# Pairing of attention score groups for row-sum weights and gather, and a new placement of the transposes and MLP output matmuls across the PSUM pools

A Trainium2 kernel in Tile, reviewed for correctness before it was run.

## The reference

~~~python
import numpy as np
import jax
import jax.numpy as jnp
def _softmax(x, axis=-1):
    return jax.nn.softmax(x, axis=axis)
def _gelu(x):
    return jax.nn.gelu(x, approximate=True)
def _silu(x):
    return jax.nn.silu(x)
def _sigmoid(x):
    return jax.nn.sigmoid(x)
def _layernorm(x, axis=-1, eps=1e-05):
    m = jnp.mean(x, axis=axis, keepdims=True)
    v = jnp.var(x, axis=axis, keepdims=True)
    return (x - m) / jnp.sqrt(v + eps)
def _scatter_add(tgt, idx, src, axis=0):
    return tgt.at[idx].add(src)
def _segment_sum(src, seg, n):
    return jax.ops.segment_sum(src, seg, n)
kernel_name = 'mk_seq_preln_d1_jaxref_r8_0c1830'
def setup_inputs(seed: int=0):
    np.random.seed(seed)
    _w = jnp.asarray
    def _L0_attn_setup():
        import jax, jax.numpy as jnp
        import numpy as np
        D, B, L, E, H, F = (6, 4, 256, 128, 16, 512)
        DH = E // H
        DECAY = 16.0
        CSCALE = 1.0
        EPS = 1e-05
        def _ln(x, w, b):
            m = jnp.mean(x, axis=-1, keepdims=True)
            v = jnp.mean(jnp.square(x - m), axis=-1, keepdims=True)
            return (x - m) * jax.lax.rsqrt(v + EPS) * w + b
        key = jax.random.key(seed)
        ks = jax.random.split(key, 10)
        s = 0.02
        f32 = jnp.float32
        return {'x': jax.random.normal(ks[0], (B, L, E), f32), 'Wq': jax.random.normal(ks[1], (D, E, E), f32) * s, 'Wk': jax.random.normal(ks[2], (D, E, E), f32) * s, 'bq': jnp.zeros((D, E), f32), 'bk': jnp.zeros((D, E), f32), 'ln1_w': jnp.ones((D, E), f32), 'ln1_b': jnp.zeros((D, E), f32), 'ln2_w': jnp.ones((D, E), f32), 'ln2_b': jnp.zeros((D, E), f32), 'ln3_w': jnp.ones((D, E), f32), 'ln3_b': jnp.zeros((D, E), f32), 'W1': jax.random.normal(ks[3], (D, F, E), f32) * s, 'b1': jnp.zeros((D, F), f32), 'W2': jax.random.normal(ks[4], (D, E, F), f32) * s, 'b2': jnp.zeros((D, E), f32)}
    _L0_attn_in = _L0_attn_setup()
    def _L0_ffn_setup():
        import jax, jax.numpy as jnp
        import numpy as np
        D_IN, D_HID = (128, 512)
        def _ternary(key, shape):
            return jax.random.randint(key, shape, -1, 2).astype(jnp.float32)
        def _tlin(x, w, s):
            return jnp.einsum('bsi,oi->bso', x, w) * s
        key = jax.random.key(seed)
        ks = jax.random.split(key, 12)
        inv = lambda fan: 1.0 / np.sqrt(fan).astype(np.float32)
        return {'x': jax.random.normal(ks[0], (4, 256, D_IN), dtype=jnp.float32), 'w1_w': _ternary(ks[1], (D_HID, D_IN)), 'w1_s': jax.random.uniform(ks[2], (D_HID,), dtype=jnp.float32) * inv(D_IN), 'w2_w': _ternary(ks[3], (D_HID, D_IN)), 'w2_s': jax.random.uniform(ks[4], (D_HID,), dtype=jnp.float32) * inv(D_IN), 'h1_w': _ternary(ks[5], (D_HID, D_HID)), 'h1_s': jax.random.uniform(ks[6], (D_HID,), dtype=jnp.float32) * inv(D_HID), 'h2_w': _ternary(ks[7], (D_HID, D_HID)), 'h2_s': jax.random.uniform(ks[8], (D_HID,), dtype=jnp.float32) * inv(D_HID), 'w3_w': _ternary(ks[9], (D_IN, D_HID)), 'w3_s': jax.random.uniform(ks[10], (D_IN,), dtype=jnp.float32) * inv(D_HID)}
    _L0_ffn_in = _L0_ffn_setup()
    _d = {'L0_attn_x': _L0_attn_in['x'], 'L0_attn_Wq': _L0_attn_in['Wq'], 'L0_attn_Wk': _L0_attn_in['Wk'], 'L0_attn_bq': _L0_attn_in['bq'], 'L0_attn_bk': _L0_attn_in['bk'], 'L0_attn_ln1_w': _L0_attn_in['ln1_w'], 'L0_attn_ln1_b': _L0_attn_in['ln1_b'], 'L0_attn_ln2_w': _L0_attn_in['ln2_w'], 'L0_attn_ln2_b': _L0_attn_in['ln2_b'], 'L0_attn_ln3_w': _L0_attn_in['ln3_w'], 'L0_attn_ln3_b': _L0_attn_in['ln3_b'], 'L0_attn_W1': _L0_attn_in['W1'], 'L0_attn_b1': _L0_attn_in['b1'], 'L0_attn_W2': _L0_attn_in['W2'], 'L0_attn_b2': _L0_attn_in['b2'], 'L0_ffn_w1_w': _L0_ffn_in['w1_w'], 'L0_ffn_w1_s': _L0_ffn_in['w1_s'], 'L0_ffn_w2_w': _L0_ffn_in['w2_w'], 'L0_ffn_w2_s': _L0_ffn_in['w2_s'], 'L0_ffn_h1_w': _L0_ffn_in['h1_w'], 'L0_ffn_h1_s': _L0_ffn_in['h1_s'], 'L0_ffn_h2_w': _L0_ffn_in['h2_w'], 'L0_ffn_h2_s': _L0_ffn_in['h2_s'], 'L0_ffn_w3_w': _L0_ffn_in['w3_w'], 'L0_ffn_w3_s': _L0_ffn_in['w3_s']}
    _x0 = _d['L0_attn_x']
    _d['L0_attn_x'] = jax.random.normal(jax.random.fold_in(jax.random.key(seed), 1), (8, 512, 128), dtype=_x0.dtype)
    del _x0
    return _d
def reference(L0_attn_x, L0_attn_Wq, L0_attn_Wk, L0_attn_bq, L0_attn_bk, L0_attn_ln1_w, L0_attn_ln1_b, L0_attn_ln2_w, L0_attn_ln2_b, L0_attn_ln3_w, L0_attn_ln3_b, L0_attn_W1, L0_attn_b1, L0_attn_W2, L0_attn_b2, L0_ffn_w1_w, L0_ffn_w1_s, L0_ffn_w2_w, L0_ffn_w2_s, L0_ffn_h1_w, L0_ffn_h1_s, L0_ffn_h2_w, L0_ffn_h2_s, L0_ffn_w3_w, L0_ffn_w3_s):
    def _L0_attn_ref(x, Wq, Wk, bq, bk, ln1_w, ln1_b, ln2_w, ln2_b, ln3_w, ln3_b, W1, b1, W2, b2):
        import jax, jax.numpy as jnp
        import numpy as np
        D, B, L, E, H, F = (6, 4, 256, 128, 16, 512)
        DH = E // H
        DECAY = 16.0
        CSCALE = 1.0
        EPS = 1e-05
        def _ln(x, w, b):
            m = jnp.mean(x, axis=-1, keepdims=True)
            v = jnp.mean(jnp.square(x - m), axis=-1, keepdims=True)
            return (x - m) * jax.lax.rsqrt(v + EPS) * w + b
        seq = x.shape[1]
        pos = jnp.arange(seq)
        rel = jnp.exp(-jnp.abs(pos[:, None] - pos[None, :]).astype(x.dtype) / DECAY)
        inv_sqrt_d = 1.0 / np.sqrt(DH)
        def layer(h, p):
            wq, wk, bq_, bk_, l1w, l1b, l2w, l2b, l3w, l3b, w1, b1_, w2, b2_ = p
            bh, sl, _ = h.shape
            q = (h @ wq.T + bq_).reshape(bh, sl, H, DH)
            k = (h @ wk.T + bk_).reshape(bh, sl, H, DH)
            scores = jnp.einsum('blhd,bmhd->bhlm', q, k) * inv_sqrt_d
            w_avg = jax.nn.softmax(scores, axis=-1).mean(axis=1)
            new_w = jax.nn.softmax(CSCALE * w_avg + rel[None], axis=-1)
            sa = jnp.einsum('blm,bme->ble', new_w, h)
            h1 = _ln(h + sa, l1w, l1b)
            h2 = _ln(h1, l2w, l2b)
            ff = jax.nn.relu(h2 @ w1.T + b1_) @ w2.T + b2_
            return (_ln(h2 + ff, l3w, l3b), None)
        out, _ = jax.lax.scan(layer, x, (Wq, Wk, bq, bk, ln1_w, ln1_b, ln2_w, ln2_b, ln3_w, ln3_b, W1, b1, W2, b2))
        return out
    def _L0_ffn_ref(x, w1_w, w1_s, w2_w, w2_s, h1_w, h1_s, h2_w, h2_s, w3_w, w3_s):
        import jax, jax.numpy as jnp
        import numpy as np
        D_IN, D_HID = (128, 512)
        def _ternary(key, shape):
            return jax.random.randint(key, shape, -1, 2).astype(jnp.float32)
        def _tlin(x, w, s):
            return jnp.einsum('bsi,oi->bso', x, w) * s
        h = jax.nn.silu(_tlin(x, w1_w, w1_s)) * _tlin(x, w2_w, w2_s)
        h = jax.nn.gelu(_tlin(h, h1_w, h1_s), approximate=False)
        h = jax.nn.gelu(_tlin(h, h2_w, h2_s), approximate=False)
        return _tlin(h, w3_w, w3_s)
    x = L0_attn_x
    x = x + _L0_attn_ref(_layernorm(x, axis=-1), L0_attn_Wq, L0_attn_Wk, L0_attn_bq, L0_attn_bk, L0_attn_ln1_w, L0_attn_ln1_b, L0_attn_ln2_w, L0_attn_ln2_b, L0_attn_ln3_w, L0_attn_ln3_b, L0_attn_W1, L0_attn_b1, L0_attn_W2, L0_attn_b2)
    x = x + _L0_ffn_ref(_layernorm(x, axis=-1), L0_ffn_w1_w, L0_ffn_w1_s, L0_ffn_w2_w, L0_ffn_w2_s, L0_ffn_h1_w, L0_ffn_h1_s, L0_ffn_h2_w, L0_ffn_h2_s, L0_ffn_w3_w, L0_ffn_w3_s)
    return x
_drawn_inputs = setup_inputs
def setup_inputs(seed=0):
    import zlib
    import numpy as np
    out = dict(_drawn_inputs(seed))
    spreads = {'L0_attn_bq': (0.0, 0.1),
     'L0_attn_bk': (0.0, 0.1),
     'L0_attn_ln1_w': (1.0, 0.2),
     'L0_attn_ln1_b': (0.0, 0.1),
     'L0_attn_ln2_w': (1.0, 0.2),
     'L0_attn_ln2_b': (0.0, 0.1),
     'L0_attn_ln3_w': (1.0, 0.2),
     'L0_attn_ln3_b': (0.0, 0.1),
     'L0_attn_b1': (0.0, 0.1),
     'L0_attn_b2': (0.0, 0.1)}
    factors = {}
    for name, (base, spread) in spreads.items():
        noise = np.random.default_rng([zlib.crc32(name.encode()), seed]).standard_normal(out[name].shape)
        drawn = base * np.exp(spread * noise) if base else spread * noise
        out[name] = jnp.asarray(drawn.astype(out[name].dtype))
    for name, factor in factors.items():
        out[name] = (out[name] * factor).astype(out[name].dtype)
    return out
~~~

## The kernel before

This version passed the check below.

~~~python
import math
from contextlib import ExitStack
import concourse.bass as bass
import concourse.tile as tile
from concourse import mybir
from concourse.masks import make_identity
from concourse._compat import with_exitstack
F32 = mybir.dt.float32
F32R = mybir.dt.float32r
I32 = mybir.dt.int32
AF = mybir.ActivationFunctionType
ALU = mybir.AluOpType
AX = mybir.AxisListType
PSUM = bass.MemoryType.PSUM
P = 128
H = 16
STRIPS = 4
PER_STRIP = H // STRIPS
QB = 32
DECAY = 16.0
EPS = 1e-5
LOW12 = -(1 << 12)
ROWS = ["ln1_w", "ln1_b", "ln2_w", "ln2_b", "ln3_w", "ln3_b", "b2"]
@with_exitstack
def attn_stack_then_ffn(ctx: ExitStack, tc: tile.TileContext, a: dict, out: bass.AP):
    nc = tc.nc
    ctx.enter_context(tc.manual_schedule())
    x = a["x"]
    B, L, E = x.shape
    D = a["bq_col"].shape[1]
    F = a["w1t"].shape[2]
    HID = a["f_w1t"].shape[1]
    assert E == P and L == 512
    LC = L // P
    FC = F // P
    HC = HID // P
    NB = P // QB
    ISD = 1.0 / math.sqrt(E // H)
    EW = E + 4
    const = ctx.enter_context(tc.tile_pool(name="const", bufs=1))
    wts = ctx.enter_context(tc.tile_pool(name="wts", bufs=1))
    state = ctx.enter_context(tc.tile_pool(name="state", bufs=1))
    proj = ctx.enter_context(tc.tile_pool(name="proj", bufs=2))
    epool = ctx.enter_context(tc.tile_pool(name="e", bufs=4))
    work = ctx.enter_context(tc.tile_pool(name="work", bufs=2))
    small = ctx.enter_context(tc.tile_pool(name="small", bufs=6))
    ps_big = ctx.enter_context(tc.tile_pool(name="ps_big", bufs=6, space=PSUM))
    ps_fix = ctx.enter_context(tc.tile_pool(name="ps_fix", bufs=1, space=PSUM))
    ps_one = ctx.enter_context(tc.tile_pool(name="ps_one", bufs=1, space=PSUM))
    ident = const.tile([P, P], F32, name="ident")
    make_identity(nc, ident)
    one_head = const.tile([P, PER_STRIP], F32, name="one_head")
    nc.vector.tensor_reduce(
        one_head, ident.rearrange("p (i j d) -> p j i d", i=STRIPS, j=PER_STRIP), AX.XY, ALU.add
    )
    mask = const.tile([P, PER_STRIP, QB], F32, name="mask")
    nc.vector.tensor_copy(mask, one_head.unsqueeze(2).to_broadcast([P, PER_STRIP, QB]))
    pick = const.tile([P, QB], F32, name="pick")
    nc.vector.tensor_reduce(
        pick, ident.rearrange("p (j l) -> p l j", j=PER_STRIP), AX.X, ALU.add
    )
    neg_half = const.tile([P, LC], F32, name="neg_half")
    nc.vector.memset(neg_half, -0.5)
    eps = const.tile([P, LC], F32, name="eps")
    nc.vector.memset(eps, EPS)
    decay = const.tile([P, 2 * LC - 1, P], F32, name="decay")
    nc.gpsimd.iota(
        decay, pattern=[[P, 2 * LC - 1], [-1, P]], base=-(LC - 1) * P, channel_multiplier=1,
        allow_small_or_imprecise_dtypes=True,
    )
    nc.scalar.activation(decay, decay, AF.Abs)
    nc.scalar.activation(decay, decay, AF.Exp, scale=-1.0 / DECAY)
    nc.scalar.activation(decay, decay, AF.Exp)
    hs = []
    for b in range(B):
        hs.append(state.tile([P, LC, EW], F32, tag=f"h{b}", name=f"h{b}"))
        nc.vector.memset(hs[b][:, :, E : E + 1], 1.0)
    x_in = {}
    def load_x(b, n):
        t = state.tile([P, LC, E], F32, tag="x", name=f"x_{n}", bufs=3)
        nc.sync.dma_start(t, x[b].rearrange("(c p) e -> p c e", p=P))
        return t
    for b in range(2):
        x_in[b] = load_x(b, f"in{b}")
    lay = {}
    def load_layer(d):
        qk = wts.tile([P, 2, E], F32, tag="wqk", name=f"wqk_{d}", bufs=2)
        nc.sync.dma_start(qk, a["wqk"][d].rearrange("t e o -> e t o"))
        w1 = wts.tile([P, F], F32, tag="w1", name=f"w1_{d}", bufs=2)
        nc.sync.dma_start(w1, a["w1t"][d])
        w2 = wts.tile([P, FC, E], F32, tag="w2", name=f"w2_{d}", bufs=2)
        nc.sync.dma_start(w2, a["w2t"][d].rearrange("(c p) e -> p c e", p=P))
        r = wts.tile([P, len(ROWS), E], F32, tag="rows", name=f"rows_{d}", bufs=2)
        nc.sync.dma_start(
            r.rearrange("p k e -> p (k e)"),
            a["rows"][d].rearrange("k e -> (k e)").partition_broadcast(P),
        )
        rows = {name: r[:, k, :] for k, name in enumerate(ROWS)}
        lay[d] = (qk, w1, w2, rows)
    cols = {}
    for name, shape in (
        ("bq_col", [P, D]), ("bk_col", [P, D]), ("b1_col", [P, D * FC]),
        ("ln2w_col", [P, D]), ("ln2b_col", [P, D]), ("f_w1s_col", [P, HC]),
        ("f_w2s_col", [P, HC]), ("f_h1s_col", [P, HC]), ("f_h2s_col", [P, HC]),
    ):
        cols[name] = wts.tile(shape, F32, tag=name, name=name)
        nc.scalar.dma_start(cols[name], a[name])
    load_layer(0)
    fw1 = wts.tile([P, HID], F32, name="fw1")
    fw2 = wts.tile([P, HID], F32, name="fw2")
    fh1 = wts.tile([P, HC, HID], F32, name="fh1")
    fh2 = wts.tile([P, HC, HID], F32, name="fh2")
    fw3 = wts.tile([P, HC, E], F32, name="fw3")
    fw3s = wts.tile([P, E], F32, name="fw3s")
    def load_ffn():
        nc.sync.dma_start(fw3, a["f_w3t"].rearrange("(c p) o -> p c o", p=P))
        nc.sync.dma_start(fw3s, a["f_w3s"].partition_broadcast(P))
    low = state.tile([P, 2 + 2 * HC], I32, name="low")
    low_row = state.tile([1, P], I32, name="low_row")
    low_any = state.tile([1, 1], I32, name="low_any")
    staged = {}
    def load_square(k):
        name, c = ("f_w1t", "f_w2t", "f_h1t", "f_h2t")[k if k < 2 else 2 + (k - 2) // HC], (k - 2) % HC
        t = staged[k] = state.tile([P, HID], F32, tag="x", name=f"square_{k}", bufs=3)
        nc.sync.dma_start(t, a[name] if k < 2 else a[name][c * P : (c + 1) * P, :])
        nc.sync.dma_start(
            (fw1, fw2)[k] if k < 2 else (fh1, fh2)[(k - 2) // HC][:, c, :], t
        )
    def low_bits(k):
        t = staged.pop(k)
        nc.vector.tensor_scalar(
            t.bitcast(I32), t.bitcast(I32), ~LOW12, None, ALU.bitwise_and
        )
        nc.vector.tensor_reduce(low[:, k : k + 1], t.bitcast(I32), AX.X, ALU.max)
    def low_bits_row():
        most = state.tile([P, 1], I32, name="low_most")
        nc.vector.tensor_reduce(most, low, AX.X, ALU.max)
        nc.sync.dma_start(low_row, most)
    def low_bits_end():
        nc.vector.tensor_reduce(low_any, low_row, AX.X, ALU.max)
    bqs = wts.tile([P, D], F32, name="bqs")
    acc = ps_fix.tile([P, L], F32, name="acc")
    def one(shape, n):
        return ps_one.tile(shape, F32, tag="one", name=n)
    def ring(shape, n):
        return ps_big.tile(shape, F32, tag="big", name=n)
    def row(t):
        return t.unsqueeze(1).to_broadcast([P, LC, E])
    class Norm:
        def __init__(self, src, dst, n):
            self.src, self.dst = src, dst
            self.n = n
            self.st = small.tile([P, LC, 6], F32, tag="st", name=f"st_{n}")
        def stats(self, lo, hi):
            for c in range(lo, hi):
                nc.vector.bn_stats(self.st[:, c, :], self.src[:, c, :])
        def aggregate(self):
            self.mv = small.tile([P, LC, 2], F32, tag="mv", name=f"mv_{self.n}")
            self.rs = small.tile([P, LC], F32, tag="rs", name=f"rs_{self.n}")
            for c in range(LC):
                nc.vector.bn_aggr(self.mv[:, c, :], self.st[:, c, :])
            nc.gpsimd.tensor_tensor(self.rs, self.mv[:, :, 1], eps, ALU.add)
            nc.gpsimd.tensor_tensor(self.rs, self.rs, neg_half, ALU.pow)
        def centre(self):
            nc.gpsimd.tensor_tensor(
                self.dst, self.src, self.mv[:, :, 0:1].to_broadcast([P, LC, E]), ALU.subtract
            )
        def scale(self):
            nc.gpsimd.tensor_tensor(
                self.dst, self.dst, self.rs.unsqueeze(2).to_broadcast([P, LC, E]), ALU.mult
            )
    def transpose(pt, src):
        for c in range(LC):
            nc.tensor.transpose(pt[:, c * P : (c + 1) * P], src[:, c, :], ident)
    def transposed(src, n):
        pt = one([P, L], f"pt_{n}")
        transpose(pt, src)
        return pt
    units = [(d, b) for d in range(D) for b in range(B)]
    U = len(units)
    PAIRS = LC * STRIPS * 2
    def tile_behind(unit, name, shape, bufs):
        last = {"z3": "m0", "uT": "m1"}
        tag, bufs = (last[name], 1) if unit.u == U - 1 else (name, bufs)
        return work.tile(shape, F32, tag=tag, name=f"{name}_{unit.n}", bufs=bufs)
    class Unit:
        def __init__(self, u):
            self.u = u
            self.d, self.b = units[u]
            self.n = f"{self.d}_{self.b}"
            self.h = hs[self.b]
            self.stacks = {}
        def norm_in(self):
            self.ln = Norm(x_in.pop(self.b), self.h[:, :, 0:E], f"in{self.b}")
        def turn_h(self, pt):
            transpose(pt, self.h[:, :, 0:E])
            self.hT = work.tile([P, L], F32, tag="hT", name=f"hT_{self.n}")
            return lambda: nc.scalar.copy(self.hT, pt)
        def project_k(self):
            d = self.d
            pk = one([P, L], f"pk_{self.n}")
            self.kT = work.tile([P, L], F32, tag="kT", name=f"kT_{self.n}", bufs=1)
            nc.tensor.matmul(pk, lay[d][0][:, 1, :], self.hT, start=True, stop=True)
            return lambda: nc.scalar.activation(
                self.kT, pk, AF.Identity, bias=cols["bk_col"][:, d : d + 1]
            )
        def project_q(self):
            d = self.d
            pq = one([P, L], f"pq_{self.n}")
            self.qT = work.tile([P, L], F32, tag="qT", name=f"qT_{self.n}", bufs=1)
            nc.tensor.matmul(pq, lay[d][0][:, 0, :], self.hT, start=True, stop=True)
            return lambda: nc.scalar.activation(
                self.qT, pq, AF.Identity, bias=bqs[:, d : d + 1], scale=ISD
            )
        def split(self, t, w):
            hi = work.tile([P, L], F32, tag=f"hi{w}", name=f"hi{w}_{self.n}", bufs=1)
            lo = work.tile([P, L], F32, tag=f"lo{w}", name=f"lo{w}_{self.n}", bufs=1)
            nc.vector.tensor_scalar(hi.bitcast(I32), t.bitcast(I32), LOW12, None, ALU.bitwise_and)
            nc.gpsimd.tensor_tensor(lo, t, hi, ALU.subtract)
            return hi, lo
        def split_k(self):
            self.kparts = self.split(self.kT, "k")
        def split_q(self):
            self.qparts = self.split(self.qT, "q")
        def stack_k(self):
            self.ks = proj.tile([P, STRIPS, L], F32, tag="ks", name=f"ks_{self.n}")
            for c in range(4):
                for i in range(STRIPS):
                    (nc.scalar if self.u == 0 and c % 2 else nc.sync).dma_start(
                        self.ks[32 * c : 32 * c + 32, i, :],
                        self.kparts[c % 2][32 * i : 32 * i + 32, :],
                    )
        def mask_q(self, two, k, lc):
            key = two, k
            if self.u == 0 and two == 0:
                pool, tag = (work, f"m{k}") if lc == 0 else (epool, "e")
                self.stacks[key] = pool.tile(
                    [P, 2, NB, PER_STRIP, QB], F32, tag=tag, name=f"m{k}_first_{lc}",
                    bufs=1 if lc == 0 else None,
                )
            elif lc == 2 * two:
                self.stacks[key] = work.tile(
                    [P, 2, NB, PER_STRIP, QB], F32, tag=f"m{k}", name=f"m{k}_{self.n}_{two}", bufs=1
                )
            m = self.stacks[key]
            part = self.qparts[k][:, lc * P : (lc + 1) * P].rearrange("p (n l) -> p n l", l=QB)
            nc.gpsimd.tensor_tensor(
                m[:, lc - 2 * two],
                part.unsqueeze(2).to_broadcast([P, NB, PER_STRIP, QB]),
                mask.unsqueeze(1).to_broadcast([P, NB, PER_STRIP, QB]),
                ALU.mult,
            )
        def stack_q(self, two, k):
            if k == 0:
                self.stacks[two] = proj.tile(
                    [P, STRIPS, 2, NB * P], F32, tag="qs", name=f"qs_{self.n}_{two}"
                )
            m = self.stacks.pop((two, k))
            for c in (2 * k, 2 * k + 1):
                for i in range(STRIPS):
                    nc.sync.dma_start(
                        self.stacks[two][32 * c : 32 * c + 32, i].rearrange("p a q -> p (a q)"),
                        m[32 * i : 32 * i + 32].rearrange("p a n j l -> p (a n j l)"),
                    )
        def stack_first(self, lc):
            if lc == 0:
                self.stacks[0] = proj.tile([P, STRIPS, 2, NB * P], F32, tag="qs", name="qs_first")
            for i in range(STRIPS):
                for c in range(4):
                    (nc.scalar if c >= 2 and lc == 0 else nc.sync).dma_start(
                        self.stacks[0][32 * c : 32 * c + 32, i, lc],
                        self.stacks[0, c // 2][32 * i : 32 * i + 32, lc].rearrange(
                            "p n j l -> p (n j l)"
                        ),
                    )
        def sum_rows(self):
            rows = lay[self.d][3]
            rows["b2s"] = wts.tile([P, E], F32, tag="b2s", name=f"b2s_{self.d}", bufs=2)
            nc.gpsimd.tensor_tensor(rows["b2s"], rows["ln2_b"], rows["b2"], ALU.add)
        def norm_a(self):
            self.ln = Norm(self.z1, self.z1, f"a{self.n}")
        def affine_a(self, k):
            rows = lay[self.d][3]
            if k == 0:
                nc.gpsimd.tensor_tensor(self.z1, self.z1, row(rows["ln1_w"]), ALU.mult)
            else:
                nc.gpsimd.tensor_tensor(self.z1, self.z1, row(rows["ln1_b"]), ALU.add)
        def norm_b(self):
            self.v = work.tile([P, LC, E], F32, tag="u", name=f"u_{self.n}", bufs=1)
            self.ln = Norm(self.z1, self.v, f"b{self.n}")
        def affine_b(self, k):
            rows = lay[self.d][3]
            if k == 0:
                self.z3 = tile_behind(self, "z3", [P, LC, E], 2)
                nc.gpsimd.tensor_tensor(self.z3, self.v, row(rows["ln2_w"]), ALU.mult)
            else:
                nc.gpsimd.tensor_tensor(self.z3, self.z3, row(rows["b2s"]), ALU.add)
        def turn_u(self, pt):
            transpose(pt, self.v)
            self.uT = tile_behind(self, "uT", [P, L], 1)
            d = self.d
            return lambda: nc.scalar.activation(
                self.uT, pt, AF.Identity,
                bias=cols["ln2b_col"][:, d : d + 1], scale=cols["ln2w_col"][:, d : d + 1],
            )
        def hidden(self, f):
            w1 = lay[self.d][1]
            if f == 0:
                self.g = work.tile([P, FC, L], F32, tag="g", name=f"g_{self.n}", bufs=1)
            pf = one([P, L], f"pf_{self.n}_{f}")
            nc.tensor.matmul(pf, w1[:, f * P : (f + 1) * P], self.uT, start=True, stop=True)
            k = self.d * FC + f
            return lambda: nc.scalar.activation(
                self.g[:, f, :], pf, AF.Relu, bias=cols["b1_col"][:, k : k + 1]
            )
        def mlp_out(self, half):
            w2 = lay[self.d][2]
            self.py = one([P, 2, E], f"py_{self.n}_{half}")
            for k in range(2):
                c = 2 * half + k
                for f in range(FC):
                    nc.tensor.matmul(
                        self.py[:, k, :], self.g[:, f, c * P : (c + 1) * P], w2[:, f, :],
                        start=(f == 0), stop=(f == FC - 1),
                    )
        def mlp_add(self, half):
            part = self.z3[:, 2 * half : 2 * half + 2, :]
            nc.vector.tensor_tensor(part, self.py, part, ALU.add)
        def norm_c(self):
            self.ln = Norm(self.z3, self.z3, f"c{self.n}")
        def affine_c(self, k):
            rows = lay[self.d][3]
            if k == 0:
                nc.gpsimd.tensor_tensor(self.z3, self.z3, row(rows["ln3_w"]), ALU.mult)
            else:
                nc.gpsimd.tensor_tensor(self.h[:, :, 0:E], self.z3, row(rows["ln3_b"]), ALU.add)
    class Group:
        def __init__(self, unit, lc, turn):
            self.unit, self.lc, self.turn = unit, lc, turn
            self.n = f"{unit.n}_{lc}_{turn}"
            self.e = epool.tile([P, NB, L], F32, tag="e", name=f"e_{self.n}")
            self.zs = small.tile([P, NB], F32, tag="zs", name=f"zs_{self.n}")
        def scores(self, half):
            un, i = self.unit, self.turn
            qs = un.stacks[self.lc // 2][:, i, self.lc % 2, :]
            ps, top = [], []
            for s in range(2):
                nb = 2 * half + s
                ps.append(ring([P, L], f"ps_{self.n}_{nb}"))
                top.append(small.tile([P, 1], F32, tag="top", name=f"top_{self.n}_{nb}", bufs=12))
                nc.tensor.matmul(
                    ps[s],
                    qs[:, nb * P : (nb + 1) * P].bitcast(F32R),
                    un.ks[:, i, :].bitcast(F32R),
                    start=True, stop=True,
                )
            def peak():
                for s in range(2):
                    nc.vector.tensor_reduce(top[s], ps[s], AX.X, ALU.max, negate=True)
            def exps():
                for s in range(2):
                    nb = 2 * half + s
                    nc.scalar.activation(
                        self.e[:, nb, :], ps[s], AF.Exp, bias=top[s],
                        accum_out=self.zs[:, nb : nb + 1],
                    )
            return peak, exps
        def weights(self):
            r = small.tile([P, NB], F32, tag="r", name=f"r_{self.n}")
            nc.vector.reciprocal(r, self.zs)
            self.rp = small.tile([P, NB, QB], F32, tag="rp", name=f"rp_{self.n}", bufs=4)
            nc.gpsimd.tensor_tensor(
                self.rp,
                pick.unsqueeze(1).to_broadcast([P, NB, QB]),
                r.unsqueeze(2).to_broadcast([P, NB, QB]),
                ALU.mult,
            )
        def gather(self):
            for nb in range(NB):
                nc.tensor.matmul(
                    acc[nb * QB : (nb + 1) * QB, :], self.rp[:, nb, :], self.e[:, nb, :],
                    start=(self.turn == 0), stop=(self.turn == STRIPS - 1),
                )
        def mix_exp(self):
            self.w = work.tile([P, LC, P], F32, tag="w", name=f"w_{self.n}")
            nc.scalar.activation(
                self.w.rearrange("p c l -> p (c l)"), acc, AF.Exp, scale=1.0 / H
            )
        def mix_turn(self):
            self.pt = transposed(self.w, f"w{self.n}")
        def mix_decay(self):
            lc = self.lc
            self.wT = work.tile([P, LC, P], F32, tag="wT", name=f"wT_{self.n}")
            nc.vector.tensor_tensor(
                self.wT.rearrange("p c l -> p (c l)"), self.pt,
                decay[:, LC - 1 - lc : 2 * LC - 1 - lc, :].rearrange("p c l -> p (c l)"), ALU.mult,
            )
        def mix_values(self):
            self.po = one([P, E + 1], f"po_{self.n}")
            for c in range(LC):
                nc.tensor.matmul(
                    self.po, self.wT[:, c, :], self.unit.h[:, c, 0 : E + 1],
                    start=(c == 0), stop=(c == LC - 1),
                )
        def mix_end(self):
            un, lc = self.unit, self.lc
            rw = small.tile([P, 1], F32, tag="rw", name=f"rw_{self.n}")
            nc.vector.reciprocal(rw, self.po[:, E : E + 1])
            nc.vector.scalar_tensor_tensor(
                un.z1[:, lc, :], self.po[:, 0:E], rw, un.h[:, lc, 0:E], ALU.mult, ALU.add
            )
    class Gate:
        def __init__(self, b):
            self.b = b
        def add(self):
            b = self.b
            self.x = xs.pop(b)
            nc.gpsimd.tensor_tensor(self.x, self.x, hs[b][:, :, 0:E], ALU.add)
            self.v = work.tile([P, LC, E], F32, tag="vf", name=f"v_{b}", bufs=1)
            self.ln = Norm(self.x, self.v, f"f{b}")
        def norm(self):
            self.add()
            self.ln.stats(0, LC)
            self.ln.aggregate()
            self.ln.centre()
            self.ln.scale()
        def turn(self, pt):
            transpose(pt, self.v)
            tag, bufs = ("hT", None) if self.b < 2 else ("qT", 1)
            self.vT = work.tile([P, L], F32, tag=tag, name=f"vT_{self.b}", bufs=bufs)
            return lambda: nc.scalar.copy(self.vT, pt)
        def split(self, dst, t, n):
            cuts.append(n)
            if len(cuts) % 2:
                m = state.tile([P, L], F32, tag="x", name=f"cut_{n}", bufs=3)
            else:
                m = work.tile([P, L], F32, tag="loq", name=f"cut_{n}", bufs=1)
            nc.vector.tensor_scalar(m.bitcast(I32), t.bitcast(I32), LOW12, None, ALU.bitwise_and)
            nc.gpsimd.tensor_copy(dst[:, 0, :].bitcast(F32R), m)
            nc.vector.tensor_tensor(dst[:, 1, :].bitcast(F32R), t, m, ALU.subtract)
        def split_input(self):
            self.vs = proj.tile([P, 2, L], F32, tag="ks", name=f"vs_{self.b}")
            self.split(self.vs, self.vT, f"v{self.b}")
        def products(self, ps, w, parts):
            n = len(w)
            for c in range(n):
                for k in range(2):
                    nc.tensor.matmul(
                        ps, w[c].bitcast(F32R), parts[c][:, k, :].bitcast(F32R),
                        start=(c == 0 and k == 0), stop=(c == n - 1 and k == 1),
                    )
        def gate_stage(self):
            b = self.b
            self.parts = proj.tile([P, HC, 2, L], F32, tag="qs", name=f"fgs_{b}")
            for o in range(HC):
                sl = slice(o * P, (o + 1) * P)
                p1, p2 = ring([P, L], f"q1_{b}_{o}"), ring([P, L], f"q2_{b}_{o}")
                self.products(p1, [fw1[:, sl]], [self.vs])
                self.products(p2, [fw2[:, sl]], [self.vs])
                sil = work.tile([P, L], F32, tag="w", name=f"sils_{b}_{o}")
                nc.scalar.activation(sil, p1, AF.Silu, scale=cols["f_w1s_col"][:, o : o + 1])
                t = work.tile([P, L], F32, tag="wT", name=f"gt_{b}_{o}")
                nc.vector.scalar_tensor_tensor(
                    t, p2, cols["f_w2s_col"][:, o : o + 1], sil, ALU.mult, ALU.mult
                )
                self.split(self.parts[:, o], t, f"g{b}_{o}")
                yield
        def hidden_stage(self, wt, sc, last):
            b = self.b
            parts = [self.parts[:, c] for c in range(HC)]
            nm = "h2" if last else "h1"
            if last:
                self.g = epool.tile([P, HC, L], F32, tag="e", name=f"g2_{b}")
            else:
                self.parts = proj.tile([P, HC, 2, L], F32, tag="qs", name=f"h1s_{b}")
            for o in range(HC):
                ph = ring([P, L], f"q{nm}_{b}_{o}")
                self.products(ph, [wt[:, c, o * P : (o + 1) * P] for c in range(HC)], parts)
                t = self.g[:, o, :] if last else work.tile(
                    [P, L], F32, tag="wT", name=f"ht_{b}_{o}"
                )
                nc.scalar.activation(t, ph, AF.Gelu, scale=cols[sc][:, o : o + 1])
                if not last:
                    self.split(self.parts[:, o], t, f"h{b}_{o}")
                yield
        def end(self, g):
            b = self.b
            po = ring([P, LC, E], f"fo_{b}")
            for c in range(LC):
                for k in range(HC):
                    nc.tensor.matmul(
                        po[:, c, :], g[:, k, c * P : (c + 1) * P], fw3[:, k, :],
                        start=(k == 0), stop=(k == HC - 1),
                    )
            y = work.tile([P, LC, E], F32, tag="kT", name=f"y_{b}", bufs=1)
            parts = ((0, 2), (2, LC)) if b == B - 1 else ((0, LC),)
            for lo, hi in parts:
                nc.vector.tensor_tensor(
                    y[:, lo:hi, :], po[:, lo:hi, :],
                    fw3s.unsqueeze(1).to_broadcast([P, hi - lo, E]), ALU.mult,
                )
                nc.gpsimd.tensor_tensor(
                    y[:, lo:hi, :], y[:, lo:hi, :], self.x[:, lo:hi, :], ALU.add
                )
                nc.sync.dma_start(
                    out[b, lo * P : hi * P].rearrange("(c p) e -> p c e", p=P), y[:, lo:hi, :]
                )
        def stage(self, k):
            if k == 0:
                yield from self.gate_stage()
            elif k == 1:
                yield from self.hidden_stage(fh1, "f_h1s_col", False)
            elif k == 2:
                yield from self.hidden_stage(fh2, "f_h2s_col", True)
            else:
                self.end(self.g)
                yield
    cuts = []
    gates = [Gate(b) for b in range(B)]
    PE_, DVE_, ACT_, RING_ = range(4)
    later = {}
    def at(step, place, fn):
        later.setdefault((step, place), []).append(fn)
    def first(step, place, fn):
        later.setdefault((step, place), []).insert(0, fn)
    def pending(step, place):
        for fn in later.pop((step, place), ()):
            fn()
    obj = [Unit(u) for u in range(U)]
    def matmuls(step, fn):
        at(step, PE_, lambda: at(step, ACT_, fn()))
    def norm_steps(base, un, make, s0, s1, s2, s3, s4):
        at(base + s0, DVE_, lambda: (make(), un.ln.stats(0, 2)))
        at(base + s1, DVE_, lambda: un.ln.stats(2, LC))
        at(base + s2, DVE_, lambda: un.ln.aggregate())
        at(base + s3, DVE_, lambda: un.ln.centre())
        at(base + s4, DVE_, lambda: un.ln.scale())
    def plan_turns(u):
        def run():
            rest = []
            if 0 <= u + 2 < U:
                rest.append(obj[u + 2].turn_h(ring([P, L], f"pt_h{u + 2}")))
            if 0 <= u - 1 < U:
                rest.append(obj[u - 1].turn_u(ring([P, L], f"pt_u{u - 1}")))
            if u >= U - 2 and u < U:
                rest.append(gates[u - U + 2].turn(ring([P, L], f"pt_v{u}")))
            return lambda: [fn() for fn in rest]
        at(u * PAIRS + PAIRS - 1 if u != -1 else 1, RING_, run)
    def plan_before(un):
        t = un.u * PAIRS
        if un.d == 0:
            first_steps = (20, 21, 26, 28, 29) if un.u == 1 else (9, 14, 26, 28, 29)
            norm_steps(t - 2 * PAIRS, un, un.norm_in, *first_steps)
        if un.u == 0:
            at(-PAIRS, DVE_, lambda: nc.vector.tensor_scalar_mul(bqs, cols["bq_col"], ISD))
        s = t - PAIRS
        matmuls(s + 3, un.project_k)
        matmuls(s + 5, un.project_q)
        at(s + 5, DVE_, un.split_k)
        at(s + 8, DVE_, un.split_q)
        at(s + 6, DVE_, un.stack_k)
        for k in range(2):
            for lc in range(2):
                at(t + 2 * k + lc, DVE_, lambda k=k, lc=lc: un.mask_q(1, k, 2 + lc))
            at(t + 2 * k + 1, DVE_, lambda k=k: un.stack_q(1, k))
        if un.b == 0:
            at(t + 3, DVE_, un.sum_rows)
        if un.u == 0:
            for lc in range(2):
                for k in range(2):
                    at(s + 18 + lc, DVE_, lambda k=k, lc=lc: un.mask_q(0, k, lc))
                at(s + 18 + lc, DVE_, lambda lc=lc: un.stack_first(lc))
            return
        for k in range(2):
            for lc in range(2):
                at(s + 18 + 2 * k + lc, DVE_, lambda k=k, lc=lc: un.mask_q(0, k, lc))
            at(s + 19 + 2 * k, DVE_, lambda k=k: un.stack_q(0, k))
    def plan_after(un):
        s = (un.u + 1) * PAIRS
        norm_steps(s, un, un.norm_a, 11, 12, 13, 14, 15)
        at(s + 16, DVE_, lambda: un.affine_a(0))
        at(s + 17, DVE_, lambda: un.affine_a(1))
        norm_steps(s, un, un.norm_b, 19, 20, 22, 23, 24)
        at(s + 25, DVE_, lambda: un.affine_b(0))
        at(s + 26, DVE_, lambda: un.affine_b(1))
        s += PAIRS
        for f, step in enumerate((11, 13, 19, 21)):
            matmuls(s + step, lambda f=f: un.hidden(f))
        for half, step in enumerate((27, 29)):
            at(s + step, PE_, lambda half=half: un.mlp_out(half))
            at(s + step, DVE_, lambda half=half: un.mlp_add(half))
        norm_steps(s, un, un.norm_c, 28, 30, PAIRS, PAIRS + 9, PAIRS + 10)
        at(s + PAIRS + 11, DVE_, lambda: un.affine_c(0))
        at(s + PAIRS + 12, DVE_, lambda: un.affine_c(1))
    def plan_group(gr, s):
        first(s + 2, DVE_, gr.weights)
        first(s + 5, PE_, gr.gather)
        if gr.turn == STRIPS - 1:
            at(s + 5, ACT_, gr.mix_exp)
            at(s + 8, PE_, gr.mix_turn)
            at(s + 8, DVE_, gr.mix_decay)
            at(s + 10, PE_, gr.mix_values)
            at(s + 10, DVE_, gr.mix_end)
    def step_rest(s):
        pending(s, PE_)
        pending(s, DVE_)
        pending(s, ACT_)
    def step_ring(s):
        for fn in later.pop((s, RING_), ()):
            fn()()
    for s in range(-2 * PAIRS, 0):
        if s % PAIRS == 0:
            u = s // PAIRS + 2
            plan_before(obj[u])
            plan_turns(u - 2)
        step_rest(s)
        step_ring(s)
    recent = []
    xs = {}
    def load_out(b):
        if b < 2:
            xs[b] = load_x(b, f"out{b}")
        elif b < B:
            tag = ("hik", "lok", "hiq", "z1")[b % 4]
            bufs = None if tag == "z1" else 1
            xs[b] = work.tile([P, LC, E], F32, tag=tag, name=f"x_out{b}", bufs=bufs)
            nc.sync.dma_start(xs[b], x[b].rearrange("(c p) e -> p c e", p=P))
    for k in range(2 + 2 * HC):
        at((U - 7 + k // 2) * PAIRS + (1, 16)[k % 2], DVE_, lambda k=k: load_square(k))
        at((U - 7 + k // 2) * PAIRS + (7, 23)[k % 2], DVE_, lambda k=k: low_bits(k))
    at((U - 1) * PAIRS + 7, DVE_, low_bits_row)
    at((U - 1) * PAIRS + 23, DVE_, low_bits_end)
    for b in range(2):
        gate, t = gates[b], (U - 2 + b) * PAIRS
        at(t - 4, DVE_, lambda b=b: load_out(b))
        at(t + 9, DVE_, gate.add)
        at(t + 14, DVE_, lambda gate=gate: gate.ln.stats(0, 2))
        at(t + 15, DVE_, lambda gate=gate: gate.ln.stats(2, LC))
        at(t + 26, DVE_, lambda gate=gate: gate.ln.aggregate())
        at(t + 28, DVE_, lambda gate=gate: gate.ln.centre())
        at(t + 29, DVE_, lambda gate=gate: gate.ln.scale())
    for u, un in enumerate(obj):
        un.z1 = work.tile([P, LC, E], F32, tag="z1", name=f"z1_{un.n}")
        if u + 2 < B:
            x_in[u + 2] = load_x(u + 2, f"in{u + 2}")
        if un.b == 4 and un.d + 1 < D:
            load_layer(un.d + 1)
        if u == U - B:
            load_ffn()
        if u + 2 < U:
            plan_before(obj[u + 2])
        plan_turns(u)
        plan_after(un)
        for pr in range(PAIRS):
            s = u * PAIRS + pr
            lc, turn, half = pr // 8, (pr // 2) % STRIPS, pr % 2
            if half == 0:
                gr = Group(un, lc, turn)
                recent = [*recent[-3:], gr]
            peak, exps = gr.scores(half)
            if half == 1:
                plan_group(gr, s)
            pending(s, PE_)
            peak()
            pending(s, DVE_)
            pending(s, ACT_)
            exps()
            step_ring(s)
    plan_turns(U)
    def finish(upto):
        for s in sorted({s for s, _ in later}):
            if s <= upto:
                step_rest(s)
                step_ring(s)
    def next_step():
        if later:
            s = min(s for s, _ in later)
            step_rest(s)
            step_ring(s)
    def done(b):
        return (U - B + b + 4) * PAIRS + 12
    def gated(b):
        vT = gates[b].vT
        gg = epool.tile([P, HC, L], F32, tag="e", name=f"fg_{b}")
        for o in range(HC):
            sl = slice(o * P, (o + 1) * P)
            p1, p2 = ring([P, L], f"p1_{b}_{o}"), ring([P, L], f"p2_{b}_{o}")
            nc.tensor.matmul(p1, fw1[:, sl], vT, start=True, stop=True)
            nc.tensor.matmul(p2, fw2[:, sl], vT, start=True, stop=True)
            sil = work.tile([P, L], F32, tag="w", name=f"sil_{b}_{o}")
            nc.scalar.activation(sil, p1, AF.Silu, scale=cols["f_w1s_col"][:, o : o + 1])
            nc.vector.scalar_tensor_tensor(
                gg[:, o, :], p2, cols["f_w2s_col"][:, o : o + 1], sil, ALU.mult, ALU.mult
            )
            next_step()
        for wt, sc, nm in ((fh1, "f_h1s_col", "h1"), (fh2, "f_h2s_col", "h2")):
            pool, tag = (proj, "qs") if nm == "h1" else (epool, "e")
            g2 = pool.tile([P, HC, L], F32, tag=tag, name=f"{nm}_{b}")
            for o in range(HC):
                ph = ring([P, L], f"p{nm}_{b}_{o}")
                for c in range(HC):
                    nc.tensor.matmul(
                        ph, wt[:, c, o * P : (o + 1) * P], gg[:, c, :],
                        start=(c == 0), stop=(c == HC - 1),
                    )
                nc.scalar.activation(g2[:, o, :], ph, AF.Gelu, scale=cols[sc][:, o : o + 1])
                if o == HC - 1 and 1 < b + 1 < B:
                    if nm == "h1":
                        load_out(b + 1)
                        finish(done(b + 1))
                        gates[b + 1].norm()
                    else:
                        gates[b + 1].turn(one([P, L], f"pt_v{b + 1}"))()
                next_step()
            gg = g2
        gates[b].end(gg)
    def run_stage(b, k, beside=()):
        beside = iter(beside)
        if 0 <= b < B:
            for _ in gates[b].stage(k):
                next(beside, lambda: None)()
                next_step()
        for fn in beside:
            fn()
    def norm_beside(b):
        if not 2 <= b < B:
            return ()
        finish(done(b))
        gate = gates[b]
        return (
            gate.add,
            lambda: gate.ln.stats(0, LC),
            lambda: (gate.ln.aggregate(), gate.ln.centre()),
            lambda: gate.ln.scale(),
        )
    def gated_split():
        load_out(2)
        load_out(3)
        gates[0].split_input()
        for b in range(B + 1):
            run_stage(b, 0)
            run_stage(b - 1, 2)
            if b + 1 < B:
                if b + 1 > 1:
                    gates[b + 1].turn(one([P, L], f"pt_w{b + 1}"))()
                gates[b + 1].split_input()
            run_stage(b, 1, norm_beside(b + 2))
            run_stage(b - 1, 3)
            if b > 0:
                load_out(b + 3)
    finish(U * PAIRS + 1)
    wide = nc.values_load(
        low_any, min_val=0, max_val=1 << 12,
        skip_runtime_bounds_check_because="it only chooses between two arms",
    )
    kept = [(o, dict(o.__dict__)) for o in [*obj[U - B :], *recent, *gates]]
    kept_later = {key: list(fns) for key, fns in later.items()}
    kept_xs = dict(xs)
    with tc.If(wide < 1) as narrow:
        gated_split()
    with narrow.Else():
        for o, d in kept:
            o.__dict__.clear()
            o.__dict__.update(d)
        later.update({key: list(fns) for key, fns in kept_later.items()})
        xs.update(kept_xs)
        for b in range(B):
            gated(b)
def _laid_out(inputs):
    import numpy as np
    A = {k: np.asarray(v) for k, v in inputs.items()}
    def col(v):
        return v.reshape(-1, P).T
    n = "L0_attn_"
    f = "L0_ffn_"
    got = {
        "x": A[n + "x"],
        "wqk": np.stack([A[n + "Wq"].transpose(0, 2, 1), A[n + "Wk"].transpose(0, 2, 1)], 1),
        "w1t": A[n + "W1"].transpose(0, 2, 1),
        "w2t": A[n + "W2"].transpose(0, 2, 1),
        "bq_col": col(A[n + "bq"]),
        "bk_col": col(A[n + "bk"]),
        "b1_col": col(A[n + "b1"]),
        "ln2w_col": col(A[n + "ln2_w"]),
        "ln2b_col": col(A[n + "ln2_b"]),
        "f_w1t": A[f + "w1_w"].T,
        "f_w2t": A[f + "w2_w"].T,
        "f_h1t": A[f + "h1_w"].T,
        "f_h2t": A[f + "h2_w"].T,
        "f_w3t": A[f + "w3_w"].T,
        "f_w1s_col": col(A[f + "w1_s"]),
        "f_w2s_col": col(A[f + "w2_s"]),
        "f_h1s_col": col(A[f + "h1_s"]),
        "f_h2s_col": col(A[f + "h2_s"]),
        "f_w3s": A[f + "w3_s"],
    }
    got["rows"] = np.stack([A[n + r] for r in ROWS], 1)
    return {k: np.ascontiguousarray(v) for k, v in got.items()}
def kernel(**inputs):
    import numpy as np
    import concourse.bacc as bacc
    from concourse.bass_utils import run_bass_kernel_spmd
    nc = bacc.Bacc("TRN2", target_bir_lowering=False, num_devices=1)
    laid = _laid_out(inputs)
    arrays, args = {}, {}
    for name, v in laid.items():
        arrays[f"in_{name}"] = v
        args[name] = nc.dram_tensor(
            f"in_{name}", v.shape, mybir.dt.from_np(v.dtype), kind="ExternalInput"
        ).ap()
    shape = laid["x"].shape
    out = nc.dram_tensor("out_0", shape, mybir.dt.float32, kind="ExternalOutput").ap()
    with tile.TileContext(nc) as tc:
        attn_stack_then_ffn(tc, args, out)
    r = run_bass_kernel_spmd(nc, [arrays], core_ids=[0])
    return r.results[0]["out_0"]
~~~

## The change

The change makes one reciprocal, one weight build and one gather serve two score groups, so small Vector and GpSimd instructions are issued half as often. It moves the MLP output tiles from the single-bank `one` pool to the six-bank ring. The transposes of `h`, `u` and the gate input go the other way, to fixed odd steps on the `one` bank. The steps of the norms and affines, and `done(b)`, are moved to fit the new places.

~~~diff
--- before.py
+++ after.py
@@ -314,9 +314,9 @@
                 self.g[:, f, :], pf, AF.Relu, bias=cols["b1_col"][:, k : k + 1]
             )
         def mlp_out(self, half):
             w2 = lay[self.d][2]
-            self.py = one([P, 2, E], f"py_{self.n}_{half}")
+            self.py = ring([P, 2, E], f"py_{self.n}_{half}")
             for k in range(2):
                 c = 2 * half + k
                 for f in range(FC):
                     nc.tensor.matmul(
@@ -334,13 +334,16 @@
                 nc.gpsimd.tensor_tensor(self.z3, self.z3, row(rows["ln3_w"]), ALU.mult)
             else:
                 nc.gpsimd.tensor_tensor(self.h[:, :, 0:E], self.z3, row(rows["ln3_b"]), ALU.add)
     class Group:
-        def __init__(self, unit, lc, turn):
+        def __init__(self, unit, lc, turn, other):
             self.unit, self.lc, self.turn = unit, lc, turn
             self.n = f"{unit.n}_{lc}_{turn}"
-            self.e = epool.tile([P, NB, L], F32, tag="e", name=f"e_{self.n}")
-            self.zs = small.tile([P, NB], F32, tag="zs", name=f"zs_{self.n}")
+            self.pair = [*other.pair, self] if turn % 2 else [self]
+            self.zs = (
+                other.zs if turn % 2
+                else small.tile([P, 2, NB], F32, tag="zs", name=f"zs_{self.n}")
+            )
         def scores(self, half):
             un, i = self.unit, self.turn
             qs = un.stacks[self.lc // 2][:, i, self.lc % 2, :]
             ps, top = [], []
@@ -357,31 +360,35 @@
             def peak():
                 for s in range(2):
                     nc.vector.tensor_reduce(top[s], ps[s], AX.X, ALU.max, negate=True)
             def exps():
+                if half == 0:
+                    self.e = epool.tile([P, NB, L], F32, tag="e", name=f"e_{self.n}")
                 for s in range(2):
                     nb = 2 * half + s
                     nc.scalar.activation(
                         self.e[:, nb, :], ps[s], AF.Exp, bias=top[s],
-                        accum_out=self.zs[:, nb : nb + 1],
+                        accum_out=self.zs[:, i % 2, nb : nb + 1],
                     )
             return peak, exps
         def weights(self):
-            r = small.tile([P, NB], F32, tag="r", name=f"r_{self.n}")
+            r = small.tile([P, 2, NB], F32, tag="r", name=f"r_{self.n}")
             nc.vector.reciprocal(r, self.zs)
-            self.rp = small.tile([P, NB, QB], F32, tag="rp", name=f"rp_{self.n}", bufs=4)
+            self.rp = small.tile([P, 2, NB, QB], F32, tag="rp", name=f"rp_{self.n}", bufs=2)
             nc.gpsimd.tensor_tensor(
-                self.rp,
-                pick.unsqueeze(1).to_broadcast([P, NB, QB]),
-                r.unsqueeze(2).to_broadcast([P, NB, QB]),
+                self.rp.rearrange("p t n l -> p (t n) l"),
+                pick.unsqueeze(1).to_broadcast([P, 2 * NB, QB]),
+                r.rearrange("p t n -> p (t n)").unsqueeze(2).to_broadcast([P, 2 * NB, QB]),
                 ALU.mult,
             )
         def gather(self):
-            for nb in range(NB):
-                nc.tensor.matmul(
-                    acc[nb * QB : (nb + 1) * QB, :], self.rp[:, nb, :], self.e[:, nb, :],
-                    start=(self.turn == 0), stop=(self.turn == STRIPS - 1),
-                )
+            for gr in self.pair:
+                for nb in range(NB):
+                    nc.tensor.matmul(
+                        acc[nb * QB : (nb + 1) * QB, :], self.rp[:, gr.turn % 2, nb, :],
+                        gr.e[:, nb, :],
+                        start=(gr.turn == 0), stop=(gr.turn == STRIPS - 1),
+                    )
         def mix_exp(self):
             self.w = work.tile([P, LC, P], F32, tag="w", name=f"w_{self.n}")
             nc.scalar.activation(
                 self.w.rearrange("p c l -> p (c l)"), acc, AF.Exp, scale=1.0 / H
@@ -535,22 +542,22 @@
         at(base + s2, DVE_, lambda: un.ln.aggregate())
         at(base + s3, DVE_, lambda: un.ln.centre())
         at(base + s4, DVE_, lambda: un.ln.scale())
     def plan_turns(u):
-        def run():
-            rest = []
-            if 0 <= u + 2 < U:
-                rest.append(obj[u + 2].turn_h(ring([P, L], f"pt_h{u + 2}")))
-            if 0 <= u - 1 < U:
-                rest.append(obj[u - 1].turn_u(ring([P, L], f"pt_u{u - 1}")))
-            if u >= U - 2 and u < U:
-                rest.append(gates[u - U + 2].turn(ring([P, L], f"pt_v{u}")))
-            return lambda: [fn() for fn in rest]
-        at(u * PAIRS + PAIRS - 1 if u != -1 else 1, RING_, run)
+        t = u * PAIRS
+        if 0 <= u + 2 < U:
+            matmuls(t + 27 if u != -1 else 1, lambda: obj[u + 2].turn_h(turned(f"h{u + 2}")))
+        elif u < U:
+            gate = gates[u + 2 - U]
+            matmuls(t + 27, lambda: gate.turn(turned(f"v{gate.b}")))
+        if 0 <= u - 1 < U:
+            matmuls(t + 29, lambda: obj[u - 1].turn_u(turned(f"u{u - 1}")))
+    def turned(n):
+        return one([P, L], f"pt_{n}")
     def plan_before(un):
         t = un.u * PAIRS
         if un.d == 0:
-            first_steps = (20, 21, 26, 28, 29) if un.u == 1 else (9, 14, 26, 28, 29)
+            first_steps = (20, 21, 26, 28, 29) if un.u == 1 else (9, 14, 18, 21, 22)
             norm_steps(t - 2 * PAIRS, un, un.norm_in, *first_steps)
         if un.u == 0:
             at(-PAIRS, DVE_, lambda: nc.vector.tensor_scalar_mul(bqs, cols["bq_col"], ISD))
         s = t - PAIRS
@@ -585,15 +592,18 @@
         at(s + 26, DVE_, lambda: un.affine_b(1))
         s += PAIRS
         for f, step in enumerate((11, 13, 19, 21)):
             matmuls(s + step, lambda f=f: un.hidden(f))
-        for half, step in enumerate((27, 29)):
-            at(s + step, PE_, lambda half=half: un.mlp_out(half))
-            at(s + step, DVE_, lambda half=half: un.mlp_add(half))
-        norm_steps(s, un, un.norm_c, 28, 30, PAIRS, PAIRS + 9, PAIRS + 10)
-        at(s + PAIRS + 11, DVE_, lambda: un.affine_c(0))
-        at(s + PAIRS + 12, DVE_, lambda: un.affine_c(1))
+        outs = (26, 30) if un.u == U - 3 else (30, 38)
+        for half, step in enumerate(outs):
+            at(s + step, RING_, lambda half=half: un.mlp_out(half))
+            at(s + step + 1, DVE_, lambda half=half: un.mlp_add(half))
+        norm_steps(s, un, un.norm_c, outs[0] + 2, outs[1] + 2, outs[1] + 3, 42, 43)
+        at(s + 44, DVE_, lambda: un.affine_c(0))
+        at(s + 45, DVE_, lambda: un.affine_c(1))
     def plan_group(gr, s):
+        if gr.turn % 2 == 0:
+            return
         first(s + 2, DVE_, gr.weights)
         first(s + 5, PE_, gr.gather)
         if gr.turn == STRIPS - 1:
             at(s + 5, ACT_, gr.mix_exp)
@@ -605,18 +615,17 @@
         pending(s, PE_)
         pending(s, DVE_)
         pending(s, ACT_)
     def step_ring(s):
-        for fn in later.pop((s, RING_), ()):
-            fn()()
+        pending(s, RING_)
     for s in range(-2 * PAIRS, 0):
         if s % PAIRS == 0:
             u = s // PAIRS + 2
             plan_before(obj[u])
             plan_turns(u - 2)
         step_rest(s)
         step_ring(s)
-    recent = []
+    recent, gr = [], None
     xs = {}
     def load_out(b):
         if b < 2:
             xs[b] = load_x(b, f"out{b}")
@@ -654,9 +663,9 @@
         for pr in range(PAIRS):
             s = u * PAIRS + pr
             lc, turn, half = pr // 8, (pr // 2) % STRIPS, pr % 2
             if half == 0:
-                gr = Group(un, lc, turn)
+                gr = Group(un, lc, turn, gr)
                 recent = [*recent[-3:], gr]
             peak, exps = gr.scores(half)
             if half == 1:
                 plan_group(gr, s)
@@ -677,9 +686,9 @@
             s = min(s for s, _ in later)
             step_rest(s)
             step_ring(s)
     def done(b):
-        return (U - B + b + 4) * PAIRS + 12
+        return (U - B + b + 3) * PAIRS + 13
     def gated(b):
         vT = gates[b].vT
         gg = epool.tile([P, HC, L], F32, tag="e", name=f"fg_{b}")
         for o in range(HC):
~~~

## The check

The check is the build for the chip, then a run in the instruction-level simulator with its race detector on. The run must end, and the outputs must be finite and agree with the reference within bounds. The ways it can end:

A. it passes
B. a data race: two accesses to the same memory (SBUF, PSUM or DRAM) that nothing orders, a PSUM bank conflict among them
C. a semaphore race: a wait that different increments can meet, or an increment or clear that is not ordered with a wait and can change what the wait sees
D. deadlock or hang: instructions wait on each other for ever, whether the build finds the cycle, the simulator stops, or the run times out
E. NaN or inf turns up in an output or on the way
F. wrong values: finite, but they differ from the reference by more than the check allows
G. a read of memory that was never written or still holds another tile's data, or an access out of bounds
H. the build refuses the kernel: no space, an operand or instruction that the hardware rules do not allow, or a check of the builder such as low-precision accumulation
I. the chip stops the program with an error

## The review, before the run

Constants: `PAIRS = LC * STRIPS * 2 = 32`. Within a step the order is scores, `PE_`, peak, `DVE_`, `ACT_`, exps, `RING_`.

**Gate transposes against the gate norm (least trust).** The old `plan_turns` emitted the gate transposes at `u * PAIRS + PAIRS - 1` in `RING_`, the very end of step t+31. The new one uses `matmuls(t + 27, lambda: gate.turn(turned(f"v{gate.b}")))` with t = u·32.
- For u = U-2 this is gate 0 at (U-2)·32+27. For u = U-1 it is gate 1 at (U-1)·32+27.
- `Gate.turn` runs `transpose(pt, self.v)`.
- The gate norms are planned with t = (U-2+b)·32, the same base, and that loop is untouched: `at(t + 26, ...aggregate())`, `at(t + 28, ...centre())`, `at(t + 29, ...scale())`.
- The first write of `self.v` is `centre` at t+28. `gate.add` at t+9 only makes the tile (`tag="vf"`, bufs=1) and writes `self.x`.

So at t+27 TensorE transposes a tile that nothing has written. No wait can help, because the writer comes later in program order and Tile can only see a write after a read. Gate 0's `vf` slot has no earlier tenant, so it holds no data. Gate 1 reads its own unwritten tile in a slot that gate 0 used last.

The matching move was made for the units: `norm_in` went from (9, 14, 26, 28, 29) to (9, 14, 18, 21, 22). Scale is therefore at 22 and `turn_h` at 27. Unit 1 keeps 28 and 29, but its turn is at step 1 of the main loop, after -32+29 = -3. Only the gates were left behind.

**`e` tiles, 4 slots.** Groups first write at steps 2g, 2g+2, 2g+4 and 2g+6. The pair's gather is at (2g+3)+5 = 2g+8 in `PE_`. The fifth tile is first written at 2g+8 in `exps`, after that gather. Safe.

**`rp`, 2 slots, and `zs`.** Weights run at s+2, gather at s+5, the next pair's weights at s+6. `zs` is shared by the pair and each half is filled before the reciprocal. Safe.

**`acc`.** Turn 0 starts each 32-partition quadrant, and turns 1 to 3 accumulate. `mix_exp` reads at s+5 in `ACT_`, and the next start is at s+9. Safe.

**`one`, 1 bank.** Odd steps: mix turn at 7, 15, 23, 31; mix values at 1, 9, 17, 25; projections 3, 5; hidden 11, 13, 19, 21; turns 27, 29. The steps are all different, and each tile is written and read within its step. Unit 1's turn at step 1 precedes the first mix. Safe.

**Ring, 6 banks.** Scores take two per step. `py` is written at the end of one step and read in `DVE_` of the next, so at most a few banks are live. The two column groups in `py` run one after the other. Safe.

**MLP timing.** Normal units: outputs 30 and 38, adds 31 and 39, stats 32 and 40, aggregate 41, affine to 45. `done(b)` gives (u+3)·32+13, which is s+45. Unit U-3 uses 26 and 30, so its adds end before the `If`. `g` is last read at (u+3)·32+6 and rewritten from +11. `z3` is released at (u+3)·32+13, before its slot is taken at +25. Safe.

**The two arms.** `kept` still restores groups and gates. The `pair` lists are not changed. The last weights run at U·32+1, inside `finish`. Safe.

**Shapes and space.** `rp` holds 2·2·NB·QB elements against 4·NB·QB before. The `(t n)` merges are contiguous. Safe.

Every unwritten byte in `v` would also reach `vT` and the output, so a NaN report or a builder refusal is the main alternative.

A 0.02, B 0.01, C 0.01, D 0.05, E 0.13, F 0.03, G 0.70, H 0.04, I 0.01

Forecast: G.

## The result

The version produced NaN or inf.

~~~text
NonfiniteError: pt_v0_32535 has 65536 nan elements, 100%
~~~

## The repair

A later version passed the same check. Against the failing version:

~~~diff
--- before.py
+++ after.py
@@ -645,9 +645,9 @@
         at(t + 9, DVE_, gate.add)
         at(t + 14, DVE_, lambda gate=gate: gate.ln.stats(0, 2))
         at(t + 15, DVE_, lambda gate=gate: gate.ln.stats(2, LC))
-        at(t + 26, DVE_, lambda gate=gate: gate.ln.aggregate())
-        at(t + 28, DVE_, lambda gate=gate: gate.ln.centre())
-        at(t + 29, DVE_, lambda gate=gate: gate.ln.scale())
+        at(t + 18, DVE_, lambda gate=gate: gate.ln.aggregate())
+        at(t + 21, DVE_, lambda gate=gate: gate.ln.centre())
+        at(t + 22, DVE_, lambda gate=gate: gate.ln.scale())
     for u, un in enumerate(obj):
         un.z1 = work.tile([P, LC, E], F32, tag="z1", name=f"z1_{un.n}")
         if u + 2 < B:
~~~

## Why

The fault is an order of issue: the gate input is transposed before it is computed.

The change rewrote `plan_turns`. For the last two units it now plans `matmuls(t + 27, lambda: gate.turn(turned(f"v{gate.b}")))`. `matmuls` runs `Gate.turn` in the `PE_` place of step t+27, and `turn` begins with `transpose(pt, self.v)`.

The writers of `self.v` were left where they stood: `at(t + 28, DVE_, lambda gate=gate: gate.ln.centre())` and `at(t + 29, DVE_, lambda gate=gate: gate.ln.scale())`. `gate.add` at t+9 creates the tile, but the only data it writes is `self.x`. The statistics and `aggregate` write `st`, `mv` and `rs`, so `centre` is the first write of `v`.

With D = 6 and B = 8, U is 48. Gate 0 belongs to u = 46, so t = 1472 in both pieces of code. The transpose is issued at step 1499, `centre` at 1500 and `scale` at 1501. In the version before the change, the transpose stood in `RING_` of step 1503, after both.

The message fits this site alone. A tile whose name begins `pt_v0` comes only from `turned` in this `elif`, since the other `pt_v` tiles are named for b + 1 of 2 or more. Its size is 128 × 512 = 65536 elements, all of them NaN. The tag `vf` has one buffer and no tile before gate 0's. Memory that was never written is filled with NaN in the simulator, and four transposes carry all of `v` into the PSUM tile.

The repair moves `aggregate` to t+18, `centre` to t+21 and `scale` to t+22. Both writes of `v` now precede the transpose at t+27. With `centre` at t+21, `aggregate` has to move as well, because `centre` reads `mv` and `scale` reads `rs`. The statistics end at t+15, so they are complete by then. The offsets equal those the change gave `norm_in` for units other than unit 1.

This cures the fault, because the transpose now reads the normalised input. The three lines sit in a loop over both early gates, so gate 1 is mended too. Every line of the repair belongs to the cure. The pairing of groups, the ring place of `py` and the new `done(b)` stayed as they were in a version that passed.

The exact offsets are not forced by order. Going by the code, 24, 25 and 26 would also come before 27 (not run).

The evidence does not settle what gate 1 would have read in the failing version, since the message names only gate 0's tile. Beyond the fact that gate 0's read went through, it also does not show what slot handling does with a tile whose first access is a read, nor what the suffix `_32535` counts.

## On a chip

By the code the fault would do harm on a chip as well: `vT` of gates 0 and 1 would be copied from bytes that their norm had not yet produced, so both batches' feed-forward results would be wrong. The all-NaN pattern comes from the simulator's fill of unwritten memory; what the chip's SBUF would hold there is not shown.

## The review in hindsight

The review found the fault and the exact lines: "So at t+27 TensorE transposes a tile that nothing has written." The step that decided it was the comparison of two schedules with the same base t, one moved and one left, together with the note that only `centre` first writes `self.v`.

It chose letter G at 0.70, while the run reported E, to which it gave 0.13. The slip is in how the read would be reported. The review itself wrote "Gate 0's `vf` slot has no earlier tenant", which leaves no other tile's bytes to read. Never-written memory is filled with NaN in the simulator; here the transpose went through and its PSUM result was the first thing to fail. Gate 0 is issued before gate 1, so the case with an earlier tenant could not come first. Given that the transpose's read goes through, as it did here, following that one sentence to the PSUM tile would have pointed to E.

## What to carry to other kernels

When a consumer is moved earlier in a hand-written schedule, list every producer of its operand for each class of object that shares the step numbers, and compare producer step and place with consumer step and place. Here the units' norm moved with the transpose where it had to (unit 1's could stay), and the gates' norm did not. Tile takes dependencies from the order of the code, so it adds no wait that would make a read written before the write see that write. In this simulator run a first-use buffer read this way showed up as NaN in the next tile computed from it, so the error named the consumer's output, not the unwritten tile.
